# A change to a kernel

A Trainium2 kernel in raw Bass. Each change is traced through the code before it is run; then its result is given, and at the end why.

## The inputs

From the reference program:

~~~python
kernel_name = 'mk_macaron_d1_jaxref_r8_df00b2'
~~~

The reference program's inputs, by name, type and shape:

~~~text
L0_attn_x: float32 [4, 512, 128]
L0_attn_Wq: float32 [128, 128]
L0_attn_Wk: float32 [128, 128]
L0_attn_Wv: float32 [128, 128]
L0_ffn_ln1_g: float32 [128]
L0_ffn_ln1_b: float32 [128]
L0_ffn_ln2_g: float32 [128]
L0_ffn_ln2_b: float32 [128]
L0_ffn_wq: float32 [128, 128]
L0_ffn_bq: float32 [128]
L0_ffn_wk: float32 [128, 128]
L0_ffn_bk: float32 [128]
L0_ffn_wv: float32 [128, 128]
L0_ffn_bv: float32 [128]
L0_ffn_wo: float32 [128, 128]
L0_ffn_bo: float32 [128]
L0_ffn_gate_w: float32 [128, 8]
L0_ffn_gate_b: float32 [8]
L0_ffn_w1: float32 [8, 128, 512]
L0_ffn_b1: float32 [8, 512]
L0_ffn_w2: float32 [8, 512, 128]
L0_ffn_b2: float32 [8, 128]
~~~

## The kernel

This version passes the check below. Parts that the changes do not touch are left out, as marked.

~~~python
from contextlib import ExitStack
import numpy as np
import concourse.bass as bass
from concourse import mybir
F32 = mybir.dt.float32
BF16 = mybir.dt.bfloat16
I32 = mybir.dt.int32
U32 = mybir.dt.uint32
ALU = mybir.AluOpType
ACT = mybir.ActivationFunctionType
AX = mybir.AxisListType
P = 128
B, T = 4, 512
TT = T // P
NT = B * TT
NH, HD = 16, 8
E, F = 8, 512
# ... lines 18 to 20 left out
GROUPS = NH // GROUP
PARTS = 3
Q_PART = (0, 0, 0, 1, 1, 2)
K_PART = (0, 1, 2, 0, 1, 0)
RUNS = ((0, 3), (3, 2), (5, 1))
STACK = len(Q_PART) * HD
SROWS = 2 * STACK
VW = HD + 1
TILES = NT + E - 1
TILES += TILES % 2
LDQK = 4
STORED = 2 * len(RUNS) * 16
# ... lines 33 to 44 stand in the diff
    n = layer * 4 * B + 1
    if rows in ("x", "u"):
        return n + PREP_ORDER.index((rows, b))
    return n + {"ffn": 2, "attn": 3}[rows] * B + b
class Tally:
    def __init__(self, sem):
        self.sem, self.n, self.base, self.per = sem, 0, None, 0
    def add(self, ins, by=1):
        ins.then_inc(self.sem, by)
        self.n += by
        return ins
# ... lines 56 to 58 left out
        self.base, self.per, self.start = i * per, per, self.n
    def leave(self, rounds):
        assert self.n - self.start == self.per, (self.n - self.start, self.per)
        self.n = self.start + rounds * self.per
        self.base = None
def ring_entries():
    order, late = {}, 0
    def put(*key):
        order[key] = len(order)
# ... lines 68 to 101 left out
DVE_READ = {key: sum(o[0] != "mT" for o in ORDER[:r + 1]) for key, r in RING.items()}
DPER = PER - 2 * GROUPS
DPRO = PRO - 1
def program(nc, x, params, experts, out):
    with ExitStack() as ctx:
        def sb(name, shape, dt=F32):
            return ctx.enter_context(nc.sbuf_tensor(name, shape, dt))
        def sem(name):
# ... lines 110 to 117 stand in the diff
        N = sb("N", [P, NT, P])
        Nb = sb("Nb", [P, 2, TT, P])
        Y = sb("Y", [P, NT, P])
        stats = sb("stats", [P, NT, 6])
        mv = sb("mv", [P, NT, 2])
        rstd = sb("rstd", [P, NT, 1])
        nhalf = sb("nhalf", [P, NT])
        shift = sb("shift", [P, NT])
        hT = sb("hT", [P, 2, T])
        rest = sb("rest", [P, 2, 2, T])
        parts = sb("parts", [P, 2, 2, PARTS, T], BF16)
        Vall = sb("Vall", [P, B, TT * NH * VW])
        Qs = [sb(f"Qs{i}", [P, NH, T], BF16) for i in range(2)]
        Ks = [sb(f"Ks{i}", [P, NH // 2, T], BF16) for i in range(2)]
# ... lines 132 to 136 left out
        MT = sb("MT", [PARTS * GROUP, 2, T], BF16)
        Pb = sb("Pb", [P, 8, 2, T])
        oS = sb("oS", [P, 2, T])
        rden = sb("rden", [P, TT, GROUP, 1])
        O = sb("O", [P, TT, P])
        OT = sb("OT", [P, T])
        tmp = sb("tmp", [P, TT, P])
        yt = sb("yt", [P, DEEP, P])
        xt = sb("xt", [P, DEEP, P])
        xT = [sb(f"xT{i}", [P, P]) for i in range(2)]
        mid = [sb(f"mid{i}", [P, FC, P]) for i in range(2)]
        identb = sb("identb", [P, P], BF16)
        L = sb("L", [P, NT, E])
        L2 = sb("L2", [P, NT, E])
        mx = sb("mx", [P, NT, 1])
        hot = sb("hot", [P, NT, E])
        cumA = sb("cumA", [P, NT, E])
        cumB = sb("cumB", [P, NT, E])
        nt = sb("nt", [P, E])
# ... lines 156 to 165 stand in the diff
        AT_pT, AT_q, AT_k, AT_v = ([flat[:, i * T:(i + 1) * T] for i in (a, a + 1)] for a in (8, 10, 12, 14))
        hT2 = Pb[:, 6:8, :, :].rearrange("p a b t -> p (a b) t")
        amx = sb("amx", [P, 2, TT])
        asum = sb("asum", [P, 2, TT])
        arec = sb("arec", [P, TT, 1])
        PS = ctx.enter_context(nc.psum_tensor("PS", [P, 8, T], F32))
        def pr(name, rows=P):
# ... lines 173 to 188 stand in the diff
            tally.add(ins)
            eng.wait_ge(tally.sem, tally.now())
        def ring_bank(n):
            return RING_BANKS[n % 3]
        block = ctx.enter_context(nc.Block())
        @block.sync
        def _(sp):
            def load_x(b):
                sp.dma_start(X[:, b * TT:(b + 1) * TT, :],
                             x[b * T:(b + 1) * T, :].rearrange("(t p) d -> p t d", p=P)).then_inc(S[f"x_loaded{b}"], 16)
            load_x(0)
            sp.dma_start(par[:, :], params).then_inc(S["loaded"], 16)
            for b in range(1, B):
                load_x(b)
            def load_stacks(i, b):
                for r in range(2):
                    for src, to in ((q_dram, Qs[i][r * STACK:(r + 1) * STACK, r::2, :]), (k_dram, Ks[i][r * STACK:(r + 1) * STACK, :, :])):
                        v = src[bass.ds(b, 1), :, :, :].rearrange("o (s r) m t -> m s (o r) t", r=2)[:, :, r, :]
                        sp.dma_start(to, v).then_inc(S[f"qk_loaded{i}"], 16)
                sp.dma_start(Vs[i][:, :, :, :].rearrange("p c h w -> p (c h w)"),
                             Vall[:, bass.ds(b, 1), :].rearrange("p o w -> p (o w)")).then_inc(S[f"v_loaded{i}"], 16)
            def load_max(n, buf, i, h0):
                sp.wait_ge(S["maxT_ready"], n)
                for p in range(PARTS):
                    sp.dma_start(Qs[i][SROWS + p:SROWS + p + 1, h0:h0 + GROUP, :],
                                 MT[p * GROUP:(p + 1) * GROUP, buf, :]).then_inc(S["max_loaded"], 16)
            def load_weights(j, i, through=None):
                e = sp.value_load(owni[0:1, bass.ds(j, 1)], min_val=0, max_val=E - 1)
# ... lines 217 to 228 stand in the diff
                    for j, dst in ((0, q_dram), (1, k_dram)):
                        sp.wait_ge(S[("q_parts", "k_parts")[j]], n + 1)
                        for g, count in RUNS:
                            to = dst[b, :, :, :].rearrange("h (d g) t -> (h d) g t", d=HD)[:, g:g + count, :]
                            src = parts[:, b % 2, j, Q_PART[g]:Q_PART[g] + 1, :].to_broadcast([P, count, T]) if j == 0 else \
                                parts[:, b % 2, j, 0:count, :]
                            sp.dma_start(to, src).then_inc(S[f"parts_stored{b % 2}"], 16)
                    if b == 1:
                        sp.wait_ge(S["parts_stored0"], STORED * (2 * layer + 1))
                        sp.wait_ge(S["v_read"], layer * B + 1)
                        if layer == 0:
                            sp.wait_ge(S["q_clear"], 1)
                        else:
                            sp.wait_ge(S["ring_full"], layer * (PRO + 2 * PER))
                        load_stacks(0, 0)
                for i in range(2):
                    sp.wait_ge(S[f"parts_stored{i}"], STORED * 2 * (layer + 1))
                sp.wait_ge(S["v_read"], B * (layer + 1))
# ... lines 247 to 256 stand in the diff
                        if k == 0:
                            sp.wait_ge(S["pv_done"], it * (4 * GROUPS) + (2 + layer * 8 * GROUPS))
                            load_stacks(1, it * 2 + 1)
                        if k == GROUPS:
                            sp.wait_ge(S["pv_done"], it * (4 * GROUPS) + (2 + 2 * GROUPS + layer * 8 * GROUPS))
                            load_stacks(0, it * (-2) + 2)
# ... lines 263 to 284 stand in the diff
                             X[:, b * TT:(b + 1) * TT, :]).then_inc(S["x_stored"], 16)
            sp.wait_ge(S["x_stored"], 16 * B)
        @block.gpsimd
        def _(pool):
            step = Tally(S["pool_step"])
            link(pool, step, nc.gpsimd.memset(nhalf[:, :], -0.5))
            link(pool, step, nc.gpsimd.memset(zero[:, :, :], 0.0))
            nc.gpsimd.memset(Qs[0][:, :, :].bitcast(F32), 0.0).then_inc(S["q_clear"], 1)
            def inverse_deviations(layer, rows, b, shifted=False):
                t = slice(b * TT, (b + 1) * TT)
                n = stat_number(layer, rows, b)
                pool.wait_ge(S["stat_done"], n)
                if shifted:
                    step.add(nc.gpsimd.tensor_scalar(shift[:, t], mv[:, t, 0], -1.0, None, ALU.mult))
                link(pool, step, nc.gpsimd.tensor_scalar(rstd[:, t, 0], mv[:, t, 1], EPS, 1.0, ALU.add, ALU.mult))
                power = nc.gpsimd.tensor_tensor(rstd[:, t, 0], rstd[:, t, 0], nhalf[:, t], ALU.pow)
                if shifted:
                    link(pool, step, power)
                    power = nc.gpsimd.tensor_tensor(shift[:, t], shift[:, t], rstd[:, t, 0], ALU.mult)
# ... lines 304 to 306 left out
                pool.wait_ge(S["mids_ready"], 2 * n + 2)
                nc.gpsimd.tensor_tensor(parts[:, b % 2, 1, 2, :], rest[:, b % 2, 1, :], parts[:, b % 2, 1, 1, :],
                                        ALU.subtract).then_inc(S["k_parts"], 1)
            def split_max(buf, ring_read):
                m, part = M[:, buf, :, :], Mp[:, buf, :, :, :]
                pool.wait_ge(S["ring_read"], ring_read)
                link(pool, step, nc.gpsimd.tensor_tensor(part[:, :, 0, :], m, zero[:, :, :], ALU.add))
# ... lines 314 to 319 stand in the diff
                for b in range(B):
                    last_part(layer, b)
                read0 = layer * (DPRO + 2 * DPER)
# ... lines 323 to 329 stand in the diff
                        n_read = DVE_READ[("max",) + lookahead(k - 1, 7, 1)] if k else 0
                        split_max((k + 1) % 2, it * DPER + (read0 + DPRO + n_read))
# ... lines 332 to 347 stand in the diff
        @block.tensor
        def _(pe):
            ident = pr("ident")
            mm = nc.tensor.matmul
            pe.wait_ge(S["loaded"], 16)
            pe.wait_ge(S["setup_done"], 1)
            def stage_prep(layer):
                for b in range(B):
                    n = layer * B + b
                    pe.wait_ge(S["rows_ready"], n + 1)
                    for c in range(TT):
                        last = nc.tensor.transpose(PS[:, 2, c * P:(c + 1) * P], Nb[:, b % 2, c, :], ident)
                    last.then_inc(S["hT_filled"], 1)
# ... lines 361 to 363 left out
                    for j, w in enumerate(("wq", "wk")):
                        mm(PS[:, 3 + j, :], pr(w), hT[:, b % 2, :], start=True, stop=True).then_inc(S["qkv_filled"], 1)
                    if b:
                        pe.wait_ge(S["v_read"], n)
                    for c in range(TT):
                        last = mm(PS[:, 5, c * P:(c + 1) * P], hT[:, b % 2, c * P:(c + 1) * P], pr("wv"), start=True, stop=True)
                    last.then_inc(S["qkv_filled"], 1)
                first_maxima(layer)
                second_maxima(layer)
            def max_scores(slot_, i, h, c):
                return mm(PS[:, slot_, :], Qs[i][0:SROWS, h, c * P:(c + 1) * P], Ks[i][0:SROWS, h // 2, :],
                          start=True, stop=True)
            def max_columns(slot_, buf):
                bank = PS[0:PARTS * GROUP, slot_, :].bitcast(BF16)
                for c in range(TT):
                    last = nc.tensor.transpose(bank[:, c * P:(c + 1) * P],
                                               Mp[:, buf, c, :, :].rearrange("p a j -> p (a j)"), identb[:, :])
                return last
# ... lines 382 to 399 left out
            def stage_heads(layer):
# ... lines 401 to 407 left out
                with pe.Fori(0, 2) as it:
# ... lines 409 to 421 left out
                    def values(k, kc):
                        i, half, y = k // GROUPS, kc // 2, kc % 2
                        w = it * (8 * 2 * GROUPS) + (layer * 32 * 2 * GROUPS // 2 + 8 * k + 4 * half + 4 + 2)
                        pe.wait_ge(S["exp_done"], w)
                        for j in range(GROUP):
                            h = (k % GROUPS) * GROUP + j
                            last = mm(PS[32 * j:32 * j + VW, 6, :], Vs[i][:, kc, h, :],
                                      Pb[:, 4 * half + j, y, :], start=(kc == 0), stop=(kc == TT - 1))
                        if y == 1:
                            last.then_inc(S["pv_done"], 1)
                    def head_rows(k):
                        s = fill(("oT", k))
                        pe.wait_ge(S["o_read"], it * (2 * GROUPS) + (layer * 4 * GROUPS + k + 1))
                        for c in range(TT):
                            last = nc.tensor.transpose(PS[:, s, c * P:(c + 1) * P], oS[:, k % 2, c * P:(c + 1) * P], ident)
                        last.then_inc(S["ring_full"], 1)
                    def outputs_T(i):
                        s = fill(("OT", i))
                        pe.wait_ge(S["ring_read"], it * DPER + (read0 + DPRO + DVE_READ["oT", GROUPS * (i + 1) - 1]))
                        for c in range(TT):
                            last = nc.tensor.transpose(PS[:, s, c * P:(c + 1) * P], O[:, c, :], ident)
                        last.then_inc(S["ring_full"], 1)
                    def project(i):
                        s = fill(("wo", i))
                        pe.wait_ge(S["ring_read"], it * DPER + (read0 + DPRO + DVE_READ["OT", i]))
                        for c in range(TT):
                            last = mm(PS[:, s, c * P:(c + 1) * P], OT[:, c * P:(c + 1) * P], pr("wo"), start=True, stop=True)
                        last.then_inc(S["ring_full"], 1)
                    for k in range(2 * GROUPS):
# ... lines 451 to 454 left out
                        for u in range(8):
                            j, half = u % 4, u // 4
                            h = (k % GROUPS) * GROUP + j
                            pe.wait_ge(S["exp_done"], it * (16 * GROUPS) + (layer * 32 * GROUPS + 8 * k + u + 1))
                            for y in range(2):
                                kc = 2 * half + y
                                last = mm(PS[:, 2 + 2 * (u % 2) + y, :], Ks[i][0:SROWS + PARTS, h // 2, kc * P:(kc + 1) * P],
                                          Qs[i][0:SROWS + PARTS, h, :], start=True, stop=True)
                            last.then_inc(S["scores_full"], 1)
# ... lines 464 to 497 left out
            def stage_routing(layer):
                for b in range(B):
                    pe.wait_ge(S["n_ready"], layer * B + b + 1)
                    for c in range(TT):
                        last = nc.tensor.transpose(PS[:, b, c * P:(c + 1) * P], N[:, b * TT + c, :], ident)
                    last.then_inc(S["hT2_filled"], 1)
                for b in range(B):
                    pe.wait_ge(S["hT2_ready"], layer * B + b + 1)
                    for c in range(TT):
                        last = mm(PS[:, 4, (b * TT + c) * E:(b * TT + c + 1) * E], hT2[:, b, c * P:(c + 1) * P],
                                  pr("gate_w"), start=True, stop=True)
                last.then_inc(S["logits_full"], 1)
                pe.wait_ge(S["hot_ready"], layer + 1)
# ... lines 511 to 522 stand in the diff
                        pe.wait_ge(S["mid_ready"], it * DEEP + (done + i + 1))
                        for c in range(FC):
                            last = mm(PS[:, 4 + i % 2, 0:P], mid[i % 2][:, c, :], W[i][:, F + c * P:F + (c + 1) * P],
                                      start=(c == 0), stop=(c == FC - 1))
                        last.then_inc(S["y_full"], 1)
                    turn(0)
                    for i in range(DEEP):
                        if i < DEEP - 1:
                            turn(i + 1)
                        pe.wait_ge(S[f"w_loaded{i}"], it * 16 + (layer * rounds * 16 + 16))
                        pe.wait_ge(S["xT_ready"], it * DEEP + (done + i + 1))
                        for c in range(FC):
                            last = mm(PS[:, 2 + i % 2, c * P:(c + 1) * P], W[i][:, c * P:(c + 1) * P], xT[i % 2][:, :],
                                      start=True, stop=True)
                        last.then_inc(S["mid_full"], 1)
                        if i:
                            result(i - 1)
                    result(DEEP - 1)
            def stage_attention():
                def front(b, c):
                    hb = hT[:, b % 2, :]
                    if c == 0:
# ... lines 545 to 547 left out
                        for t in range(TT):
                            last = nc.tensor.transpose(PS[:, 0, t * P:(t + 1) * P], Nb[:, b % 2, t, :], ident)
                        last.then_inc(S["a_hT_filled"], 1)
                    elif c < 3:
# ... lines 552 to 554 left out
                        mm(PS[:, c, :], pr("aq" if c == 1 else "ak"), hb, start=True, stop=True).then_inc(S["a_qkv_full"], 1)
                    else:
                        for t in range(TT):
                            last = mm(PS[:, 0, t * P:(t + 1) * P], hb[:, t * P:(t + 1) * P], pr("av"), start=True, stop=True)
                        last.then_inc(S["a_qkv_full"], 1)
                def scores(b, c):
# ... lines 561 to 565 left out
                    mm(PS[:, 3 + c % 2, 0:w], AT_q[b % 2][:, c * P:w], AT_k[b % 2][:, 0:w],
# ... lines 567 to 572 left out
                def turn(b, c):
# ... lines 574 to 576 left out
                    for kc in range(c + 1):
                        last = nc.tensor.transpose(PS[:, 5 + c % 2, kc * P:(kc + 1) * P], AT_p[b % 2][:, c, kc * P:(kc + 1) * P], ident)
                    last.then_inc(S["a_pT_full"], 1)
                def sums(b, c):
# ... lines 581 to 585 left out
                    for kc in range(c + 1):
                        last = mm(PS[:, 7, c * P:(c + 1) * P], AT_pT[c % 2][:, kc * P:(kc + 1) * P],
                                  AT_v[b % 2][:, kc * P:(kc + 1) * P], start=(kc == 0), stop=(kc == c))
                    if c == TT - 1:
                        last.then_inc(S["a_o_full"], 1)
# ... lines 591 to 610 left out
        def _(act):
            activation = nc.scalar.activation
            act.wait_ge(S["loaded"], 16)
            for i in range(2):
                activation(Ks[i][SROWS:P, :, :].rearrange("p h t -> p (h t)"),
                           par[SROWS:P, 0:1].to_broadcast([P - SROWS, NH // 2 * T]), ACT.Identity,
                           bias=pr("ones")[SROWS:P, 0:1], scale=0.0).then_inc(S["k_ones"], 1)
            act.wait_ge(S["setup_done"], 1)
            def stage_prep(layer):
                def rows(b):
# ... lines 621 to 623 left out
                    for c in range(TT):
                        t = b * TT + c
                        last = activation(Nb[:, b % 2, c, :], U[:, t, :], ACT.Identity, bias=shift[:, t:t + 1], scale=rstd[:, t, :])
                    last.then_inc(S["rows_ready"], 1)
                def turned(b):
                    act.wait_ge(S["hT_filled"], layer * B + b + 1)
                    activation(hT[:, b % 2, :], PS[:, 2, :], ACT.Identity, bias=pr("b1"), scale=pr("g1")).then_inc(S["hT_ready"], 1)
                def firsts(b):
# ... lines 632 to 634 left out
                    for j, bias in ((0, "bq"), (1, "bk")):
                        act.wait_ge(S["qkv_filled"], 3 * n + 1 + j)
                        activation(parts[:, b % 2, j, 0, :], PS[:, 3 + j, :], ACT.Identity, bias=pr(bias)).then_inc(S["firsts_ready"], 1)
# ... lines 638 to 652 left out
            def stage_heads(layer):
                start = layer * (PRO + 2 * PER)
                act.wait_ge(S["ring_full"], start + 17)
                activation(MT[:, 0, :], PS[0:PARTS * GROUP, ring_bank(16), :].bitcast(BF16)[:, 0:T], ACT.Copy).then_inc(S["maxT_ready"], 1)
                with act.Fori(0, 2) as it:
# ... lines 658 to 663 left out
                    for k in range(2 * GROUPS):
                        for u in range(8):
                            half = u // 4
                            act.wait_ge(S["scores_full"], it * (16 * GROUPS) + (layer * 32 * GROUPS + 8 * k + u + 1))
                            if u % 4 == 0:
                                act.wait_ge(S["pv_done"], it * (4 * GROUPS) + (layer * 8 * GROUPS + 2 * k + half + 1))
                            activation(Pb[:, u, :, :], PS[:, 2 + 2 * (u % 2):4 + 2 * (u % 2), :], ACT.Exp,
                                       scale=float(HD) ** -0.5).then_inc(S["exp_done"], 1)
                            if u == 4 and k:
                                read_heads(k - 1)
                            if u == 3:
                                s = filled(("mT", k + 1))
                                activation(MT[:, (k + 1) % 2, :], PS[0:PARTS * GROUP, s, :].bitcast(BF16)[:, 0:T],
                                           ACT.Copy).then_inc(S["maxT_ready"], 1)
                    read_heads(2 * GROUPS - 1)
            def stage_routing(layer):
                for b in range(B):
                    act.wait_ge(S["hT2_filled"], layer * B + b + 1)
                    activation(hT2[:, b, :], PS[:, b, :], ACT.Identity, bias=pr("b2"), scale=pr("g2")).then_inc(S["hT2_ready"], 1)
            def stage_experts(layer):
                with act.Fori(0, TILES // DEEP) as it:
                    for i in range(DEEP):
                        act.wait_ge(S["mid_full"], it * DEEP + (layer * TILES + i + 1))
                        for c in range(FC):
                            last = activation(mid[i % 2][:, c, :], PS[:, 2 + i % 2, c * P:(c + 1) * P], ACT.Relu,
                                              bias=W[i][:, 2 * F + c:2 * F + c + 1])
                        last.then_inc(S["mid_ready"], 1)
            def stage_attention():
                def front(b, c):
# ... lines 693 to 697 left out
                    if c == 1:
                        activation(AT_q[b % 2], PS[:, 1, :], ACT.Copy, scale=float(P) ** -0.5).then_inc(S["a_qk_read"], 1)
# ... lines 700 to 725 left out
                    stage_attention()
        @block.vector
        def _(dve):
            v = nc.vector
            step = Tally(S["dve_step"])
            v.memset(PS[:, 6, :], 0.0)
            v.memset(Vall[:, :, :].rearrange("p b (c w) -> p (b c) w", w=VW)[:, :, HD:VW], 1.0).then_inc(S["v_ones"], 1)
            def setup():
# ... lines 734 to 740 stand in the diff
                    step.add(v.bn_stats(stats[:, t, :], src[:, t, :]))
                dve.wait_ge(step.sem, step.now())
                for t in range(b * TT, (b + 1) * TT):
                    last = v.bn_aggr(mv[:, t, :], stats[:, t, :])
                last.then_inc(S["stat_done"], 1)
            def normalise(layer, rows, b, dst, src):
                dve.wait_ge(S["rstd_ready"], stat_number(layer, rows, b))
                for c in range(TT):
                    t = b * TT + c
                    last = v.tensor_scalar(dst[:, c, :], src[:, t, :], mv[:, t, 0:1], rstd[:, t, :], ALU.subtract, ALU.mult)
                return last
            def stage_prep(layer):
                def rests(b):
                    n = layer * B + b
                    for j, bias in ((0, "bq"), (1, "bk")):
                        dve.wait_ge(S["firsts_ready"], 2 * n + j + 1)
                        v.scalar_tensor_tensor(rest[:, b % 2, j, :], PS[:, 3 + j, :], pr(bias), parts[:, b % 2, j, 0, :],
                                               ALU.add, ALU.subtract).then_inc(S["rests_ready"], 1)
                    dve.wait_ge(S["qkv_filled"], 3 * n + 3)
                    Vb = Vall[:, b, :].rearrange("p (c h w) -> p c h w", h=NH, w=VW)
                    v.tensor_tensor(Vb[:, :, :, 0:HD], PS[:, 5, :].rearrange("p (c h d) -> p c h d", c=TT, d=HD),
                                    pr("bv").rearrange("p (h d) -> p h d", d=HD).unsqueeze(1).to_broadcast([P, TT, NH, HD]),
                                    ALU.add).then_inc(S["v_read"], 1)
# ... lines 764 to 768 left out
                for rows, b in PREP_ORDER:
# ... lines 770 to 775 left out
                    else:
                        link(dve, step, normalise(layer, "x", b, U[:, b * TT:(b + 1) * TT, :], X))
# ... lines 778 to 795 left out
            def stage_heads(layer):
                start = layer * (PRO + 2 * PER)
                read0 = layer * (DPRO + 2 * DPER)
                with dve.Fori(0, 2) as it:
# ... lines 800 to 805 left out
                    def normalise_heads(k):
                        s = filled(("oT", k))
                        bank = PS[:, s, :].rearrange("p (c j w) -> p c j w", c=TT, j=GROUP)
                        link(dve, step, v.reciprocal(rden[:, :, :, :], bank[:, :, :, HD:HD + 1]))
                        h0 = (k % GROUPS) * GROUP * HD
                        v.tensor_tensor(O[:, :, h0:h0 + GROUP * HD].rearrange("p c (j d) -> p c j d", d=HD),
                                        bank[:, :, :, 0:HD], rden[:, :, :, :].to_broadcast([P, TT, GROUP, HD]),
                                        ALU.mult).then_inc(S["ring_read"], 1)
# ... lines 814 to 816 left out
                    def project(i):
                        s = filled(("wo", i))
                        Ub = U[:, bass.ds((it * 2 + i) * TT, TT), :]
                        bo = pr("bo").unsqueeze(1).to_broadcast([P, TT, P])
                        v.tensor_tensor(tmp[:, :, :], PS[:, s, :].rearrange("p (c d) -> p c d", d=P), bo, ALU.add)\
                            .then_inc(S["ring_read"], 1)
                        dve.wait_ge(S["ring_read"], it * DPER + (read0 + DPRO + DVE_READ["wo", i]))
                        link(dve, step, v.tensor_tensor(Ub, Ub, tmp[:, :, :], ALU.add))
# ... lines 825 to 837 left out
                        if what == "max":
                            max_pass(*late.pop(0))
                        elif what == "oT":
                            normalise_heads(k)
                        elif what == "OT":
                            outputs_T(1)
                        elif what == "wo":
                            project(1)
# ... lines 846 to 853 stand in the diff
                    normalise(layer, "ffn", b, N[:, b * TT:(b + 1) * TT, :], U).then_inc(S["n_ready"], 1)
                dve.wait_ge(S["logits_full"], layer + 1)
                gb = pr("gate_b").unsqueeze(1).to_broadcast([P, NT, E])
                io = pr("iota").unsqueeze(1).to_broadcast([P, NT, E])
                link(dve, step, v.tensor_tensor(L[:, :, :], PS[:, 4, 0:NT * E].rearrange("p (t e) -> p t e", e=E), gb, ALU.add))
                link(dve, step, v.tensor_reduce(mx[:, :, 0], L[:, :, :], AX.X, ALU.max))
                link(dve, step, v.tensor_tensor(L2[:, :, :], L[:, :, :], mx[:, :, :].to_broadcast([P, NT, E]), ALU.is_equal))
                link(dve, step, v.tensor_tensor(L[:, :, :], L2[:, :, :], io, ALU.mult))
                link(dve, step, v.tensor_reduce(mx[:, :, 0], L[:, :, :], AX.X, ALU.min))
                v.tensor_tensor(hot[:, :, :], io, mx[:, :, :].to_broadcast([P, NT, E]), ALU.is_equal).then_inc(S["hot_ready"], 1)
                dve.wait_ge(S["ranks_full"], layer + 1)
                tot = PS[:, 5, P:2 * P].rearrange("p (t e) -> p t e", e=E)
                rank = PS[:, 5, 0:P].rearrange("p (t e) -> p t e", e=E)
                link(dve, step, v.tensor_copy(cumA[:, :, :], tot))
                src, dst, d = cumA, cumB, 1
                while d < NT:
                    step.add(v.tensor_copy(dst[:, 0:d, :], src[:, 0:d, :]))
                    link(dve, step, v.tensor_tensor(dst[:, d:NT, :], src[:, d:NT, :], src[:, 0:NT - d, :], ALU.add))
                    src, dst, d = dst, src, 2 * d
                link(dve, step, v.tensor_scalar(nt[:, :], src[:, NT - 1, :], float(P - 1), 1.0 / P, ALU.add, ALU.mult))
                link(dve, step, v.tensor_scalar(nti[:, :], nt[:, :], -0.498, None, ALU.add))
                link(dve, step, v.tensor_copy(nt[:, :], nti[:, :]))
                link(dve, step, v.tensor_copy(ends[:, 0, :], nt[:, :]))
                a, z, d = 0, 1, 1
                while d < E:
# ... lines 879 to 888 stand in the diff
                link(dve, step, v.tensor_tensor(src[:, :, :], src[:, :, :], rank, ALU.add))
# ... lines 890 to 896 stand in the diff
                    def turned(i):
# ... lines 898 to 905 stand in the diff
                    for i in range(DEEP):
                        if i < DEEP - 1:
                            turned(i + 1)
                        if i:
# ... lines 910 to 916 stand in the diff
                                       X[:, t, :].rearrange("p t d -> p (t d)"), ALU.mult, ALU.add).then_inc(S["ffn_done"], 1)
            def stage_attention():
                def updated(b):
                    finish_ffn(0, b)
                    dve.wait_ge(S["ffn_done"], b + 1)
                    statistics(0, "attn", b, X)
                def rows(b):
# ... lines 924 to 926 left out
                def maxima(b, c):
# ... lines 928 to 930 left out
                    link(dve, step, v.tensor_tensor(bank[:, w - P:w], bank[:, w - P:w], pr("causal"), ALU.add))
# ... lines 932 to 936 left out
                def add_up(b):
                    dve.wait_ge(S["a_o_full"], b + 1)
                    t = slice(b * TT, (b + 1) * TT)
                    link(dve, step, v.reciprocal(arec[:, :, 0], asum[:, b % 2, :]))
                    v.tensor_tensor(tmp[:, :, :], PS[:, 7, :].rearrange("p (c d) -> p c d", d=P),
                                    arec[:, :, :].to_broadcast([P, TT, P]), ALU.mult).then_inc(S["a_o_read"], 1)
                    dve.wait_ge(S["a_o_read"], b + 1)
                    link(dve, step, v.tensor_tensor(X[:, t, :], X[:, t, :], tmp[:, :, :], ALU.add))
# ... lines 945 to 969 left out
def kernel(**inputs):
    import concourse.bacc as bacc
    from concourse.bass_utils import run_bass_kernel_spmd as run
    a = {k.removeprefix("L0_"): np.asarray(v) for k, v in inputs.items()}
    cols = {n: np.zeros((P, hi - lo), np.float32) for n, (lo, hi) in _AT.items()}
    for n in ("wq", "wk", "wv", "wo", "gate_w"):
        cols[n] = a["ffn_" + n]
    for n, m in (("aq", "attn_Wq"), ("ak", "attn_Wk"), ("av", "attn_Wv")):
        cols[n] = a[m]
    for n in ("bv", "bo", "gate_b"):
        cols[n] = np.broadcast_to(a["ffn_" + n][None, :], cols[n].shape)
    for n, m in (("g1", "ln1_g"), ("b1", "ln1_b"), ("g2", "ln2_g"), ("b2", "ln2_b"), ("bq", "bq"), ("bk", "bk")):
        cols[n] = a["ffn_" + m][:, None]
    i, j = np.arange(P)[:, None], np.arange(P)[None, :]
    cols["ident"] = (i == j).astype(np.float32)
    cols["before"] = (i < j).astype(np.float32)
# ... lines 986 to 992 stand in the diff
        a["ffn_w2"].reshape(E, FC, P, P).transpose(0, 2, 1, 3).reshape(E, P, FC * P),
        a["ffn_b1"].reshape(E, FC, P).transpose(0, 2, 1),
        np.broadcast_to(a["ffn_b2"][:, None, :], (E, P, P)),
    ], axis=2))
    arrays = {"x": np.ascontiguousarray(a["attn_x"].reshape(B * T, P)), "params": params, "experts": experts}
    nc = bacc.Bacc("TRN2", target_bir_lowering=False, num_devices=1)
    aps = [nc.dram_tensor(n, v.shape, F32, kind="ExternalInput").ap() for n, v in arrays.items()]
    out = nc.dram_tensor("out", (B * T, P), F32, kind="ExternalOutput").ap()
    program(nc, *aps, out)
    r = run(nc, [arrays], core_ids=[0])
    return r.results[0]["out"].reshape(B, T, P)
~~~

## The check

Each version is built for the chip and then run in the instruction-level simulator with its race detector on. The run must end, and the outputs must be finite and agree with the reference within bounds. A version can fail by a data race, a semaphore race, a deadlock, NaN or inf, wrong values, a read of memory that it has not written, or a refusal by the build. The simulator fills memory that was never written with NaN and refuses most reads of bytes that still belong to an earlier tile. The race detector takes semaphore waits and drains, with what follows from them, as order. Queue order serves between TensorE's matmuls and transposes, except in the row-tile case below; on another engine it does not order a compute instruction's write after an earlier compute instruction's read, whatever the distance. It also counts as data races, when nothing orders them, two engines on one PSUM bank and 32-partition quadrant, reads included; two matmuls from different row tiles of one tiling mode into one bank and quadrant; and two Pool instructions in which different Q7 cores both read or both write the same 16 partitions, the cores being counted from each operand's start partition. A wait on an engine's compute instruction covers its earlier compute instructions. Most reads of SBUF or PSUM bytes last written under another tensor's name are refused, padding included.

## Change 1, to the kernel above

~~~diff
--- before.py
+++ after.py
@@ -33,12 +33,13 @@
 _AT, _W = {}, 0
 for _name, _n in (("ident", P), ("wq", P), ("wk", P), ("wv", P), ("wo", P), ("aq", P), ("ak", P), ("av", P),
                   ("bv", P), ("bo", P), ("causal", P), ("before", P), ("ones", P), ("gate_w", E), ("gate_b", E),
-                  ("g1", 1), ("b1", 1), ("g2", 1), ("b2", 1), ("bq", 1), ("bk", 1), ("iota", E), ("tile", 24)):
+                  ("g1", 1), ("b1", 1), ("g2", 1), ("b2", 1), ("bq", 1), ("bk", 1), ("iota", E), ("tile", TILES),
+                  ("place", P), ("token", NT)):
     _AT[_name] = (_W, _W + _n)
     _W += _n
 PARAMS = _W
 DEEP = 6
-HALF = DEEP // 2
+BEHIND = 3
 EW = F + FC * P + FC + P
 PREP_ORDER = (("x", 0), ("x", 1), ("x", 2), ("u", 0), ("x", 3), ("u", 1), ("u", 2), ("u", 3))
 def stat_number(layer, rows, b):
@@ -110,8 +111,8 @@
             return ctx.enter_context(nc.semaphore(name))
         q_dram = nc.dram_tensor("q_stacks", (B, NH, STACK, T), BF16).ap()
         k_dram = nc.dram_tensor("k_stacks", (B, NH, STACK, T), BF16).ap()
-        xs_dram = nc.dram_tensor("sorted_in", (TILES * P, P), F32).ap()
-        ys_dram = nc.dram_tensor("sorted_out", (TILES * P, P), F32).ap()
+        n_dram = nc.dram_tensor("expert_in", (NT * P, P), F32).ap()
+        y_dram = nc.dram_tensor("expert_out", (NT * P + 1, P), F32).ap()
         par = sb("par", [P, PARAMS])
         X = sb("X", [P, NT, P])
         U = sb("U", [P, NT, P])
@@ -156,10 +157,15 @@
         nti = sb("nti", [P, E], I32)
         ends = sb("ends", [P, 2, E])
         slotf = sb("slotf", [P, NT])
-        slot = sb("slot", [P, NT], U32)
-        owner = sb("owner", [P, 24, E])
-        ownf = sb("ownf", [P, 24])
-        owni = sb("owni", [P, 24], I32)
+        tilei = sb("tilei", [P, NT], I32)
+        tilef = sb("tilef", [P, NT, 1])
+        placef = sb("placef", [P, NT, 1])
+        inTile = sb("inTile", [P, NT, TILES])
+        tok_in = sb("tok_in", [P, TILES], U32)
+        tok_out = sb("tok_out", [P, TILES], U32)
+        owner = sb("owner", [P, TILES, E])
+        ownf = sb("ownf", [P, TILES])
+        owni = sb("owni", [P, TILES], I32)
         flat = Pb[:, :, :, :].rearrange("p a b t -> p (a b t)")
         W = [flat[:, i * EW:(i + 1) * EW] for i in range(DEEP)]
         AT_p = [flat[:, i * TT * T:(i + 1) * TT * T].rearrange("p (c t) -> p c t", t=T) for i in range(2)]
@@ -173,16 +179,17 @@
             a, b = _AT[name]
             return par[0:rows, a:b]
         S = {n: sem(n) for n in (
-            "x_loaded0", "x_loaded1", "x_loaded2", "x_loaded3", "loaded", "x_stored", "zeros_ready", "zeroed",
+            "x_loaded0", "x_loaded1", "x_loaded2", "x_loaded3", "loaded", "x_stored",
             "q_clear", "v_ones", "k_ones", "setup_done", "dve_step", "pool_step",
             "stat_done", "rstd_ready", "rows_ready", "hT_filled", "hT_ready", "qkv_filled", "v_read",
             "firsts_ready", "rests_ready", "mids_ready", "q_parts", "k_parts", "parts_stored0", "parts_stored1",
             "qk_loaded0", "qk_loaded1", "v_loaded0", "v_loaded1",
             "ring_full", "ring_read", "maxT_ready", "max_split", "max_loaded",
             "scores_full", "exp_done", "pv_done", "o_read",
-            "n_ready", "hT2_filled", "hT2_ready", "logits_full", "hot_ready", "ranks_full", "slots_ready", "scattered",
-            "w_loaded0", "w_loaded1", "w_loaded2", "w_loaded3", "w_loaded4", "w_loaded5", "xt_loaded0", "xt_loaded1", "xt_full", "xT_ready", "mid_full", "mid_ready", "y_full", "y_ready",
-            "y_stored0", "y_stored1", "gathered0", "gathered1", "gathered2", "gathered3", "ffn_done",
+            "n_ready", "hT2_filled", "hT2_ready", "logits_full", "hot_ready", "ranks_full", "owners_ready", "places_ready", "tokens_full", "tokens_ready", "n_stored",
+            "w_loaded0", "w_loaded1", "w_loaded2", "w_loaded3", "w_loaded4", "w_loaded5", "xt_loaded0", "xt_loaded1", "xt_loaded2", "xt_loaded3", "xt_loaded4", "xt_loaded5", "xt_full", "xT_ready", "mid_full", "mid_ready", "y_full", "y_ready",
+            "y_stored0", "y_stored1", "y_stored2", "y_stored3", "y_stored4", "y_stored5", "yt_free",
+            "y_loaded0", "y_loaded1", "y_loaded2", "y_loaded3", "ffn_done",
             "a_rows", "a_hT_filled", "a_hT_ready", "a_qkv_full", "a_qk_read", "a_v_read", "a_s_full", "a_max", "a_exp",
             "a_pT_full", "a_pT_read", "a_pT3_read", "a_o_full", "a_o_read")}
         def link(eng, tally, ins):
@@ -217,12 +224,6 @@
                 if through is not None:
                     sp.wait_ge(S["y_ready"], through)
                 sp.dma_start(W[i], experts[bass.ds(e, 1), :, :].rearrange("o p w -> p (o w)")).then_inc(S[f"w_loaded{i}"], 16)
-            def rows_of(dram, j):
-                return dram[bass.ds(j * (HALF * P), HALF * P), :].rearrange("(i p) d -> p i d", p=P)
-            def load_rows(j, half):
-                sp.dma_start(xt[:, half * HALF:(half + 1) * HALF, :], rows_of(xs_dram, j)).then_inc(S[f"xt_loaded{half}"], 16)
-            def store_rows(j, half):
-                sp.dma_start(rows_of(ys_dram, j), yt[:, half * HALF:(half + 1) * HALF, :]).then_inc(S[f"y_stored{half}"], 16)
             for layer in range(2):
                 for b in range(B):
                     n = layer * B + b
@@ -247,10 +248,6 @@
                 mt = layer * (1 + 2 * 2 * GROUPS)
                 load_max(mt + 1, 0, 0, 0)
                 if layer == 0:
-                    sp.wait_ge(S["zeros_ready"], 1)
-                    for half in range(2):
-                        sp.dma_start(xs_dram.rearrange("(j p) d -> p j d", p=P)[:, half * 12:(half + 1) * 12, :],
-                                     N[:, 0:12, :]).then_inc(S["zeroed"], 16)
                     sp.wait_ge(S["q_clear"], 2)
                 with sp.Fori(0, 2) as it:
                     for k in range(2 * GROUPS):
@@ -263,22 +260,22 @@
                         kk = k + 1
                         load_max(it * (2 * GROUPS) + (mt + 1 + kk), kk % 2, (kk // GROUPS) % 2, (kk % GROUPS) * GROUP)
                 sp.wait_ge(S["max_loaded"], 16 * PARTS * (1 + 4 * GROUPS) * (layer + 1))
-                sp.wait_ge(S["slots_ready"], layer + 1)
+                for b in range(B):
+                    sp.wait_ge(S["n_ready"], layer * B + b + 1)
+                    sp.dma_start(n_dram[b * T:(b + 1) * T, :].rearrange("(t p) d -> p t d", p=P),
+                                 N[:, b * TT:(b + 1) * TT, :]).then_inc(S["n_stored"], 16)
+                sp.wait_ge(S["owners_ready"], layer + 1)
                 for i in range(DEEP):
                     load_weights(i, i)
-                sp.wait_ge(S["scattered"], 16 * NT * (layer + 1))
-                for half in range(2):
-                    load_rows(half, half)
                 rounds = TILES // DEEP
                 with sp.Fori(0, rounds - 1) as it:
-                    for half in range(2):
-                        for i in range(half * HALF, (half + 1) * HALF):
-                            load_weights(it * DEEP + (DEEP + i), i, it * DEEP + (2 + layer * TILES + i + 1))
-                        store_rows(it * 2 + half, half)
-                        load_rows(it * 2 + (2 + half), half)
-                for half in range(2):
-                    sp.wait_ge(S["y_ready"], 2 + layer * TILES + TILES - DEEP + HALF * (half + 1))
-                    store_rows((rounds - 1) * 2 + half, half)
+                    for i in range(DEEP):
+                        load_weights(it * DEEP + (DEEP + i), i, it * DEEP + (2 + layer * TILES + i + 1))
+                for i in range(DEEP):
+                    sp.wait_ge(S[f"y_stored{i}"], 16 * rounds * (layer + 1))
+                for b in range(B):
+                    sp.dma_start(Y[:, b * TT:(b + 1) * TT, :],
+                                 y_dram[b * T:(b + 1) * T, :].rearrange("(t p) d -> p t d", p=P)).then_inc(S[f"y_loaded{b}"], 16)
             for b in range(B):
                 sp.wait_ge(S["ffn_done"], B + b + 1)
                 sp.dma_start(out[b * T:(b + 1) * T, :].rearrange("(t p) d -> p t d", p=P),
@@ -314,6 +311,9 @@
                 link(pool, step, nc.gpsimd.tensor_tensor(Mr[:, :, :], m, part[:, :, 0, :], ALU.subtract))
                 link(pool, step, nc.gpsimd.tensor_tensor(part[:, :, 1, :], Mr[:, :, :], zero[:, :, :], ALU.add))
                 nc.gpsimd.tensor_tensor(part[:, :, 2, :], Mr[:, :, :], part[:, :, 1, :], ALU.subtract).then_inc(S["max_split"], 1)
+            def freed(layer, j):
+                pool.wait_ge(S[f"y_stored{j % DEEP}"], 16 * (TILES // DEEP * layer + j // DEEP + 1))
+                pool.sem_inc(S["yt_free"], 1)
             for layer in range(2):
                 for rows, b in PREP_ORDER:
                     inverse_deviations(layer, rows, b, shifted=(rows == "u"))
@@ -323,7 +323,6 @@
                 split_max(0, read0 + 16)
                 if layer == 0:
                     nc.gpsimd.memset(Qs[1][:, :, :].bitcast(F32), 0.0).then_inc(S["q_clear"], 1)
-                    nc.gpsimd.memset(N[:, :, :], 0.0).then_inc(S["zeros_ready"], 1)
                 with pool.Fori(0, 2) as it:
                     step.enter(it, 2 * GROUPS * 3)
                     for k in range(2 * GROUPS):
@@ -332,16 +331,24 @@
                 step.leave(2)
                 for b in range(B):
                     inverse_deviations(layer, "ffn", b)
-                pool.wait_ge(S["zeroed"], 32)
-                pool.wait_ge(S["slots_ready"], layer + 1)
-                for t in range(NT):
-                    nc.gpsimd.indirect_dma_start(xs_dram, bass.IndirectOffsetOnAxis(slot[:, t:t + 1], 0),
-                                                 N[:, t, :], None).then_inc(S["scattered"], 16)
-                for i in range(2):
-                    pool.wait_ge(S[f"y_stored{i}"], 16 * (TILES // DEEP * (layer + 1) + 1))
-                for t in range(NT):
-                    nc.gpsimd.indirect_dma_start(Y[:, t, :], None, ys_dram,
-                                                 bass.IndirectOffsetOnAxis(slot[:, t:t + 1], 0)).then_inc(S[f"gathered{t // TT}"], 16)
+                pool.wait_ge(S["tokens_ready"], layer + 1)
+                pool.wait_ge(S["n_stored"], 16 * B * (layer + 1))
+                def fetch(j):
+                    nc.gpsimd.indirect_dma_start(xt[:, j % DEEP, :], None, n_dram,
+                                                 bass.IndirectOffsetOnAxis(tok_in[:, j:j + 1], 0)).then_inc(S[f"xt_loaded{j % DEEP}"], 16)
+                for j in range(DEEP):
+                    fetch(j)
+                for j in range(TILES):
+                    if j + DEEP < TILES:
+                        pool.wait_ge(S["xt_full"], layer * TILES + j + 1)
+                        fetch(j + DEEP)
+                    pool.wait_ge(S["y_ready"], 2 + layer * TILES + j + 1)
+                    nc.gpsimd.indirect_dma_start(y_dram, bass.IndirectOffsetOnAxis(tok_out[:, j:j + 1], 0),
+                                                 yt[:, j % DEEP, :], None).then_inc(S[f"y_stored{j % DEEP}"], 16)
+                    if j >= BEHIND:
+                        freed(layer, j - BEHIND)
+                for j in range(TILES - BEHIND, TILES):
+                    freed(layer, j)
                 if layer == 0:
                     for b in range(B):
                         inverse_deviations(layer, "attn", b)
@@ -511,12 +518,16 @@
                 flat = hot[:, :, :].rearrange("p t e -> p (t e)")
                 mm(PS[:, 5, 0:P], pr("before"), flat, start=True, stop=True)
                 mm(PS[:, 5, P:2 * P], pr("ones"), flat, start=True, stop=True).then_inc(S["ranks_full"], 1)
+                for b in range(B):
+                    pe.wait_ge(S["places_ready"], layer * B + b + 1)
+                    for t in range(b * TT, (b + 1) * TT):
+                        last = mm(PS[:, 6, 0:TILES], Y[:, t, :], inTile[:, t, :], start=(t == 0), stop=(t == NT - 1))
+                last.then_inc(S["tokens_full"], 1)
             def stage_experts(layer):
                 done, rounds = layer * TILES, TILES // DEEP
                 with pe.Fori(0, rounds) as it:
                     def turn(i):
-                        if i % HALF == 0:
-                            pe.wait_ge(S[f"xt_loaded{i // HALF}"], it * 16 + (layer * rounds * 16 + 16))
+                        pe.wait_ge(S[f"xt_loaded{i}"], it * 16 + (layer * rounds * 16 + 16))
                         nc.tensor.transpose(PS[:, i % 2, 0:P], xt[:, i, :], ident).then_inc(S["xt_full"], 1)
                     def result(i):
                         pe.wait_ge(S["y_ready"], it * DEEP + (done + i + 1))
@@ -734,7 +745,7 @@
                 dve.wait_ge(S["loaded"], 16)
                 link(dve, step, v.tensor_copy(identb[:, :], pr("ident")))
                 for name, n in (("pv_done", 2), ("exp_done", 2), ("y_ready", 2),
-                                ("y_stored0", 16), ("y_stored1", 16), ("setup_done", 1)):
+                                ("yt_free", DEEP), ("setup_done", 1)):
                     dve.sem_inc(S[name], n)
             def statistics(layer, rows, b, src):
                 for t in range(b * TT, (b + 1) * TT):
@@ -846,8 +857,6 @@
                 step.leave(2)
             def stage_routing(layer):
                 dve.wait_ge(S["ring_read"], (layer + 1) * (DPRO + 2 * DPER))
-                if layer == 0:
-                    dve.wait_ge(S["zeroed"], 32)
                 for b in range(B):
                     statistics(layer, "ffn", b, U)
                 for b in range(B):
@@ -879,10 +888,10 @@
                     step.add(v.tensor_copy(ends[:, z, 0:d], ends[:, a, 0:d]))
                     link(dve, step, v.tensor_tensor(ends[:, z, d:E], ends[:, a, d:E], ends[:, a, 0:E - d], ALU.add))
                     a, z, d = z, a, 2 * d
-                link(dve, step, v.tensor_tensor(owner[:, :, :], pr("tile").unsqueeze(2).to_broadcast([P, 24, E]),
-                                                ends[:, a, :].unsqueeze(1).to_broadcast([P, 24, E]), ALU.is_ge))
+                link(dve, step, v.tensor_tensor(owner[:, :, :], pr("tile").unsqueeze(2).to_broadcast([P, TILES, E]),
+                                                ends[:, a, :].unsqueeze(1).to_broadcast([P, TILES, E]), ALU.is_ge))
                 link(dve, step, v.tensor_reduce(ownf[:, :], owner[:, :, :], AX.X, ALU.add))
-                link(dve, step, v.tensor_scalar(owni[:, :], ownf[:, :], float(E - 1), None, ALU.min))
+                v.tensor_scalar(owni[:, :], ownf[:, :], float(E - 1), None, ALU.min).then_inc(S["owners_ready"], 1)
                 link(dve, step, v.tensor_tensor(nt[:, :], ends[:, a, :], nt[:, :], ALU.subtract))
                 link(dve, step, v.tensor_scalar(nt[:, :], nt[:, :], float(P), None, ALU.mult))
                 link(dve, step, v.tensor_tensor(src[:, :, :], src[:, :, :], tot, ALU.subtract))
@@ -890,7 +899,21 @@
                 link(dve, step, v.tensor_tensor(src[:, :, :], src[:, :, :], nt[:, :].unsqueeze(1).to_broadcast([P, NT, E]), ALU.add))
                 link(dve, step, v.tensor_tensor(src[:, :, :], src[:, :, :], hot[:, :, :], ALU.mult))
                 link(dve, step, v.tensor_reduce(slotf[:, :], src[:, :, :], AX.X, ALU.add))
-                v.tensor_copy(slot[:, :], slotf[:, :]).then_inc(S["slots_ready"], 1)
+                link(dve, step, v.tensor_scalar(tilei[:, :], slotf[:, :], 1.0 / P, -0.498, ALU.mult, ALU.add))
+                link(dve, step, v.tensor_copy(tilef[:, :, 0], tilei[:, :]))
+                step.add(v.scalar_tensor_tensor(placef[:, :, 0], tilef[:, :, 0], -float(P), slotf[:, :], ALU.mult, ALU.add))
+                link(dve, step, v.tensor_tensor(inTile[:, :, :], pr("tile").unsqueeze(1).to_broadcast([P, NT, TILES]),
+                                                tilef[:, :, :].to_broadcast([P, NT, TILES]), ALU.is_equal))
+                link(dve, step, v.tensor_tensor(inTile[:, :, :], inTile[:, :, :],
+                                                pr("token").unsqueeze(2).to_broadcast([P, NT, TILES]), ALU.mult))
+                for b in range(B):
+                    t = slice(b * TT, (b + 1) * TT)
+                    v.tensor_tensor(Y[:, t, :], pr("place").unsqueeze(1).to_broadcast([P, TT, P]),
+                                    placef[:, t, :].to_broadcast([P, TT, P]), ALU.is_equal).then_inc(S["places_ready"], 1)
+                dve.wait_ge(S["tokens_full"], layer + 1)
+                v.tensor_scalar(tok_out[:, :], PS[:, 6, 0:TILES], float(NT * P), None, ALU.add)
+                v.tensor_scalar(tok_in[:, :], PS[:, 6, 0:TILES], float(NT * P), float(NT * P - 1), ALU.add, ALU.min)\
+                    .then_inc(S["tokens_ready"], 1)
             def stage_experts(layer):
                 done, rounds = layer * TILES, TILES // DEEP
                 with dve.Fori(0, rounds) as it:
@@ -898,8 +921,7 @@
                         dve.wait_ge(S["xt_full"], it * DEEP + (done + i + 1))
                         v.tensor_scalar(xT[i % 2][:, :], PS[:, i % 2, 0:P], pr("g2"), pr("b2"), ALU.mult, ALU.add).then_inc(S["xT_ready"], 1)
                     def result(i):
-                        if i % HALF == 0:
-                            dve.wait_ge(S[f"y_stored{i // HALF}"], it * 16 + (layer * rounds * 16 + 16))
+                        dve.wait_ge(S["yt_free"], it * DEEP + (done + i + 1))
                         dve.wait_ge(S["y_full"], it * DEEP + (done + i + 1))
                         v.tensor_tensor(yt[:, i, :], PS[:, 4 + i % 2, 0:P], W[i][:, 2 * F + FC:EW], ALU.add).then_inc(S["y_ready"], 1)
                     turned(0)
@@ -910,7 +932,7 @@
                             result(i - 1)
                     result(DEEP - 1)
             def finish_ffn(layer, b):
-                dve.wait_ge(S[f"gathered{b}"], 16 * TT * (layer + 1))
+                dve.wait_ge(S[f"y_loaded{b}"], 16 * (layer + 1))
                 t = slice(b * TT, (b + 1) * TT)
                 link(dve, step, v.tensor_tensor(U[:, t, :], U[:, t, :], Y[:, t, :], ALU.add))
                 v.scalar_tensor_tensor(X[:, t, :].rearrange("p t d -> p (t d)"), U[:, t, :].rearrange("p t d -> p (t d)"), 0.5,
@@ -986,7 +1008,9 @@
     cols["ones"] = np.ones((P, P), np.float32)
     cols["causal"] = np.where(j <= i, 0.0, -3e38).astype(np.float32)
     cols["iota"] = np.broadcast_to(np.arange(E, dtype=np.float32)[None, :] - E, (P, E))
-    cols["tile"] = np.broadcast_to(np.arange(24, dtype=np.float32)[None, :], (P, 24))
+    cols["tile"] = np.broadcast_to(np.arange(TILES, dtype=np.float32)[None, :], (P, TILES))
+    cols["place"] = np.broadcast_to(np.arange(P, dtype=np.float32)[None, :], (P, P))
+    cols["token"] = (np.arange(NT)[None, :] * P + i - NT * P).astype(np.float32)
     params = np.ascontiguousarray(np.concatenate([cols[n] for n in _AT], axis=1))
     experts = np.ascontiguousarray(np.concatenate([
         a["ffn_w1"],
~~~

### Trace

1. The hunks in order.
- Constants: `tile` becomes TILES wide; `place` (P) and `token` (NT) are new; BEHIND=3 replaces HALF.
- DRAM: `n_dram` (2048 rows) and `y_dram` (2049 rows) replace xs and ys.
- SBUF: `slot` goes; `tilei`, `tilef`, `placef`, `inTile`, `tok_in`, `tok_out` come.
- Semaphores: xt_loaded and y_stored become six each; `yt_free`, `owners_ready`, `places_ready`, `tokens_full`, `tokens_ready`, `n_stored`, `y_loaded*` are new.
- SP: row loads, row stores and zeroing go; N stores and Y loads come.
- Pool: the N memset goes; it gathers xt per tile, scatters yt and increments `yt_free`.
- PE: 16 accumulating matmuls into bank 6; `turn` waits per buffer.
- DVE: setup counts, removed `zeroed` wait, index arithmetic, `yt_free` wait, `finish_ffn` wait.
- Host: columns `tile`, `place`, `token`.

2. Sizes. TILES = 16+8-1 = 23, then 24; the constant precedes `_AT`. Four rounds of six tiles. par grows by 144 floats (576 B), inTile is 1536 B, the small tensors are under 400 B. The tensors make about 195,000 B per partition against about 208 KiB, and growth is about 2.5 KB. No space question remains.

3. Do the indices come out right? `tilei` is slot/128-0.498, converted as the retained `nti` line does: slot 127 gives 0.494→0, slot 128 gives 0.502→1. `placef` = slot-128*tile. `step.add(placef)` precedes a `link`, whose wait covers it. `inTile` is the one-hot tile times token-2048, from -2048 to -1. The product `Y[:, t, :]`.T @ `inTile[:, t, :]` puts token-2048 at [place, tile] and 0 in empty places. `tok_out` = token or 2048, the spare row; `tok_in` is capped at 2047. The host's `i` is a column, so `token` is [P, NT] and matches the row order of the `n_dram` store. Every fetched row is initialised, so removing the zero fill leaves no unwritten read.

4. Bank 6. Did its last reader finish before the token matmuls? PE waits `o_read` in `head_rows` for the last k, then `hot_ready`. The first matmul has start at t==0, so the Trainium skill's PSUM page has the old bits cleared over the bank's quadrants; the other 15 accumulate, and no other group opens there meanwhile. DVE waits `tokens_full` before reading. Later writers of bank 6 come after the experts, whose first transpose needs `xt_loaded0`, hence `tokens_ready`. That increment is on the second DVE read and covers the first. In layer 1 `values` writes only rows 32j..32j+8; the other rows hold finite attention data instead of zeros, and `normalise_heads` reads only its VW columns per head. Harmless.

5. Y as a scratch buffer. DVE writes the place masks per b and increments `places_ready`; PE waits layer*4+b+1 before reading, and inTile was linked earlier. SP overwrites Y after all six y_stored reach 64*(layer+1), downstream of `tokens_full`. In layer 1 DVE rewrites Y after its own linked U add. Ordered both ways.

6. owners_ready. The owni write now carries this increment instead of a link; no later DVE line in the chain reads owni. SP loads weights earlier than before. W[5] covers floats 5780..6935 of Pb, while hT2 starts at 6144. Could the DMA overwrite hT2 under PE? `logits_full` follows its reads and DVE waits on it before owni. Closed.

7. N stores. `n_ready` layer*4+b+1 precedes each; `n_stored` is awaited at 64*(layer+1), a full total. Layer 1's N rewrite comes after pool passed that wait and the experts ended. The layer 1 `n_dram` stores follow xt_loaded of all layer 0 gathers through PE and DVE. Removing the zero memset removes the only other N writer, and both `zeroed` waits go with SP's zeroing DMAs.

8. xt ring. At j=0 pool waits xt_full 1 and fetches tile 6 into buffer 0; PE's wait for it is 32. At j=17 it fetches tile 23. Each xt_loaded{i} has one DMA in flight, and its next increment needs the xt_full of the preceding use. Layer 1 begins after y_ready of tile 23, which implies all transposes. No two counts mix.

9. yt ring. `yt_free` starts at 6. Tile 0 waits for 1 and tile 6 for 7, given by `freed(0)` in pool iteration 3 after y_stored0 ≥ 16. Tile 23 waits for 24, met by `freed(17)` in iteration 20. Iteration 20 needs only the result of tile 20, so no cycle forms. Six more increments at the end make 30; layer 1's first wait is 25. The initial increment is DVE's own and precedes every pool increment, which all descend from DVE results. `sem_inc` runs on the sequencer, but the preceding wait is the store's full completion count, which the DMA page of the skill names as the sign that data has landed.

10. PE against pool: `turn(j+6)` needs the fetch of iteration j, behind y_ready of tile j-1, whose matmul PE issued long before. Weight reloads wait y_ready of the old occupant, 2+layer*24+i+1 at it=0. The loop does not hang.

11. y_dram. Tokens occupy distinct rows 0..2047, all written before SP loads them. Row 2048 receives at least 3072-2048 = 1024 writes, repeated inside one scatter and between neighbours. Pool waits only for the store three behind, so scatters j and j-1 can be in flight together, both naming row 2048 when both tiles have padding; trailing empty tiles are such a pair. Can wrong data reach an output? The skill's DMA page says one writer's data remains for a repeated plain-copy index, and nothing reads row 2048. Values are safe. Whether the detector resolves indirect rows is not shown; the base version issues 16 unordered scatters into one tensor and passes, so whole-tensor ranges are not compared, but those rows were unique. This stays a possible B.

12. finish_ffn. y_loaded{b} gets one DMA per layer, awaited at 16*(layer+1). Layer 1 scatters into y_dram follow these loads through DVE. Closed.

13. Weighing. Counts, banks, index arithmetic and reuse of Y all hold. The riskiest new access is the repeated dummy row in overlapping scatters; its contents are never read, since SP loads rows 0..2047 only. The forecast is a pass, with a data race on that row as the main alternative.

Verdict before the run: it passes the check (chance of passing: 69 in 100).

### Result

The version failed with a data race.

~~~text
RaceCondition: Single-core race (core 0)
WRITE(expert_out) without proper synchronization with prior op WRITE(expert_out) that updates y_stored3 to 16, but this WRITE only waited on y_stored3 >= 0. Both are SDMA packets (numbered per (queue, engine) ring, over the whole run, in the order their producers registered them): prior is packets on SWDGE queue 0 (qPoolDynamic) engines 0,1,2,3,4,5,6,7,8,9,10,11,12,13,14,15 (#13 on engine 0); current is packets on SWDGE queue 0 (qPoolDynamic) engines 8,9,10,11,12,13,14,15 (#17 on engine 0): the two DMAs spray these bytes over their engines differently (or the simulator does not know which engi [cut]
Prior Instruction I-1153 :  PL DMACopy out=[dt.float32@expert_out_set:[[128, 2049], [1, 128]]] in=[dt.float32@yt_set+384:[[768, 128], [1, 128]], dt.uint32@tok_out_set+3:[[24, 128], [1, 1]], R[Pool_last_index_1151]] queue=qPoolDynamic mode=Copy oob_is_err=True cce_op=AluOpType.bypass single_packet=False ant_dge_precooked=False  update:S[y_stored3]+=16
Current Instruction I-1173 :  PL DMACopy out=[dt.float32@expert_out_set:[[128, 2049], [1, 128]]] in=[dt.float32@yt_set+640:[[768, 128], [1, 128]], dt.uint32@tok_out_set+5:[[24, 128], [1, 1]], R[Pool_last_index_1171]] queue=qPoolDynamic mode=Copy oob_is_err=True cce_op=AluOpType.bypass single_packet=False ant_dge_precooked=False  update:S[y_stored5]+=16
~~~

## Trying a fix

Step 11 found it: I-1153 stores tile 3, I-1173 tile 5, both writing spare row 2048 of `expert_out`; at j=5 pool has awaited only up to `freed(1)`, hence y_stored3 >= 0. The engine note is cut. Distinct spare rows keep `BEHIND` and also cure repeats within one scatter.

~~~diff
--- before.py
+++ after.py
@@ -35,5 +35,5 @@
                   ("bv", P), ("bo", P), ("causal", P), ("before", P), ("ones", P), ("gate_w", E), ("gate_b", E),
                   ("g1", 1), ("b1", 1), ("g2", 1), ("b2", 1), ("bq", 1), ("bk", 1), ("iota", E), ("tile", TILES),
-                  ("place", P), ("token", NT)):
+                  ("place", P), ("token", NT), ("spare", TILES)):
     _AT[_name] = (_W, _W + _n)
     _W += _n
@@ -113,5 +113,5 @@
         k_dram = nc.dram_tensor("k_stacks", (B, NH, STACK, T), BF16).ap()
         n_dram = nc.dram_tensor("expert_in", (NT * P, P), F32).ap()
-        y_dram = nc.dram_tensor("expert_out", (NT * P + 1, P), F32).ap()
+        y_dram = nc.dram_tensor("expert_out", ((NT + TILES) * P, P), F32).ap()
         par = sb("par", [P, PARAMS])
         X = sb("X", [P, NT, P])
@@ -905,6 +905,7 @@
                 link(dve, step, v.tensor_tensor(inTile[:, :, :], pr("tile").unsqueeze(1).to_broadcast([P, NT, TILES]),
                                                 tilef[:, :, :].to_broadcast([P, NT, TILES]), ALU.is_equal))
+                link(dve, step, v.tensor_tensor(slotf[:, :], pr("token"), slotf[:, :], ALU.subtract))
                 link(dve, step, v.tensor_tensor(inTile[:, :, :], inTile[:, :, :],
-                                                pr("token").unsqueeze(2).to_broadcast([P, NT, TILES]), ALU.mult))
+                                                slotf[:, :].unsqueeze(2).to_broadcast([P, NT, TILES]), ALU.mult))
                 for b in range(B):
                     t = slice(b * TT, (b + 1) * TT)
@@ -912,7 +913,7 @@
                                     placef[:, t, :].to_broadcast([P, TT, P]), ALU.is_equal).then_inc(S["places_ready"], 1)
                 dve.wait_ge(S["tokens_full"], layer + 1)
-                v.tensor_scalar(tok_out[:, :], PS[:, 6, 0:TILES], float(NT * P), None, ALU.add)
-                v.tensor_scalar(tok_in[:, :], PS[:, 6, 0:TILES], float(NT * P), float(NT * P - 1), ALU.add, ALU.min)\
-                    .then_inc(S["tokens_ready"], 1)
+                link(dve, step, v.tensor_tensor(ownf[:, :], PS[:, 6, 0:TILES], pr("spare"), ALU.add))
+                v.tensor_copy(tok_out[:, :], ownf[:, :])
+                v.tensor_scalar(tok_in[:, :], ownf[:, :], float(NT * P - 1), None, ALU.min).then_inc(S["tokens_ready"], 1)
             def stage_experts(layer):
                 done, rounds = layer * TILES, TILES // DEEP
@@ -1012,4 +1013,5 @@
     cols["place"] = np.broadcast_to(np.arange(P, dtype=np.float32)[None, :], (P, P))
     cols["token"] = (np.arange(NT)[None, :] * P + i - NT * P).astype(np.float32)
+    cols["spare"] = (np.arange(TILES)[None, :] * P + i + NT * P).astype(np.float32)
     params = np.ascontiguousarray(np.concatenate([cols[n] for n in _AT], axis=1))
     experts = np.ascontiguousarray(np.concatenate([
~~~

Filled places sum to token-2048-slot, and adding 2048+slot returns the token; empty places keep 2048+128*tile+place, at most 5119 of 5120 rows. Every scatter of a layer then names different rows. The integers stay exact in fp32. `slotf` and `ownf` are rewritten only after linked waits cover their readers, and `par` grows by 96 bytes. The remaining risk is a second race that this one hid, perhaps in the new rings. Chance of passing: 84 in 100.

The patched version passed the check.

The pass bears out that the shared spare row was the race; the row number is inferred, since the message prints none. The patched version was not run on a chip. The patch cures the fault between scatters and the repeats inside one, at the price of 3071 more rows in `expert_out`, and keeps the overlap. Waiting for store j-1 before scatter j would be another place, but gives up overlap and leaves the repeats inside one scatter. The `slotf` and `ownf` hunks were not tested alone.

## Why change 1 failed

Two DMA writes to the same bytes with no wait between them count as a race here, whether or not the bytes are ever read; the message shows this. Before the change the scatters were just as unordered, but every token had its own slot, so no two of them named one row.

On a chip the output is not harmed: SP loads only rows 0 to 2047, and the skill's DMA page says a repeated row in one plain-copy scatter keeps one writer's data. The failing version was not run on a chip.

The trace in hindsight. Step 11 found the place but weighed it wrongly. It showed that two scatters in flight both name row 2048, then held "Values are safe" against a checker that fails unordered writes whether or not anything reads them.

It also noted that the passing kernel's 16 unordered scatters have unique rows. That pass fits a detector that resolves rows; whole-tensor comparison would have flagged them. With repeated rows the same reasoning points to a data race, yet the last step ranked it as an alternative to a pass.

The distance was miscounted too. "Pool waits only for the store three behind" is off by one: `freed(layer, j - BEHIND)` stands after the scatter, so scatter j has waited only through store j-4. That leaves three earlier stores open, and the reported pair is two tiles apart, not only j and j-1.

The index arithmetic of step 3, the `yt_free` counts of step 9 and the 1024 padding writes of step 11 recount correctly. The patched version changes only how the indices are formed and where padding lands.

To carry over. When a scatter gains a dummy row for padding, list every DMA that can be in flight with another and name that row: under this checker two unordered writes fail even if nothing reads the row.
